# A change to a kernel

A Trainium2 kernel in Tile for eight cores. Each change is traced through the code before it is run; then its result is given, and at the end why.

## The inputs

From the reference program:

~~~python
kernel_name = 'mk_sandwich_d1_jaxref_r8_ef7f6a'
~~~

The reference program's inputs, by name, type and shape, before any split over the cores:

~~~text
L0_attn_hidden_states: bfloat16 [2, 2048, 256]
L0_attn_Wqkv: bfloat16 [4096, 256]
L0_attn_bqkv: bfloat16 [4096]
L0_attn_Wz: bfloat16 [2048, 256]
L0_attn_bz: bfloat16 [2048]
L0_attn_Wb: bfloat16 [16, 256]
L0_attn_bb: bfloat16 [16]
L0_attn_Wa: bfloat16 [16, 256]
L0_attn_ba: bfloat16 [16]
L0_attn_conv_w: bfloat16 [4096, 4]
L0_attn_conv_b: bfloat16 [4096]
L0_attn_dt_bias: bfloat16 [16]
L0_attn_A_log: bfloat16 [16]
L0_attn_norm_w: bfloat16 [128]
L0_attn_Wout: bfloat16 [256, 2048]
L0_attn_bout: bfloat16 [256]
L0_ffn_sw1: bfloat16 [128, 256]
L0_ffn_swg: bfloat16 [128, 256]
L0_ffn_sw2: bfloat16 [256, 128]
L0_ffn_rw1: bfloat16 [16, 128, 64]
L0_ffn_rwg: bfloat16 [16, 128, 64]
L0_ffn_rw2: bfloat16 [16, 64, 128]
L0_ffn_Wg: bfloat16 [16, 256]
L0_ffn_Wdown: bfloat16 [64, 256]
L0_ffn_Wup: bfloat16 [256, 64]
L0_ffn_biases: bfloat16 [16]
~~~

## The kernel

This version passes the check below. Parts that the changes do not touch are left out, as marked.

~~~python
import numpy as np
import concourse.bass as bass
from concourse import mybir
DT = mybir.dt
F32, F16, BF16 = DT.float32, DT.float16, DT.bfloat16
AF = mybir.ActivationFunctionType
ALU = mybir.AluOpType
AX = mybir.AxisListType
GROUPS = [list(range(8))]
NC = 16
G4 = ("core_b", "hbm")
def input_shard_spec():
    return {
        "L0_attn_Wz": (G4, None),
        "L0_attn_bz": (G4,),
        "L0_attn_Wb": (G4, None),
        "L0_attn_bb": (G4,),
        "L0_attn_Wa": (G4, None),
        "L0_attn_ba": (G4,),
        "L0_attn_dt_bias": (G4,),
        "L0_attn_A_log": (G4,),
        "L0_attn_Wout": (None, G4),
    }
def _table():
    p = np.arange(128)[:, None]
    f = np.arange(128)[None, :]
# ... lines 27 to 50 left out
    for h in range(4):
        ex[h, 32 * h:32 * h + 16] = 1.0
        ex[4 + h, 32 * h + 16:32 * h + 32] = -1.0
    return np.ascontiguousarray(
        np.concatenate([ident] + cols + [nst, i32, ex, mneg, sel.reshape(128, 1024)], axis=1)
    )
def kernel(tc, ins, outs):
    nc = tc.nc
    A = {k[len("L0_attn_"):]: v for k, v in ins.items() if k.startswith("L0_attn_")}
    Fi = {k[len("L0_ffn_"):]: v for k, v in ins.items() if k.startswith("L0_ffn_")}
    out = outs[0]
    V, S, PE, P, SY = nc.vector, nc.scalar, nc.tensor, nc.gpsimd, nc.sync
# ... lines 63 to 73 left out
    with es:
        cp = es.enter_context(tc.sbuf_pool(name="const", bufs=1))
        ps = es.enter_context(tc.psum_pool(name="ps", bufs=1))
        def ptile0(tag, shape, dtype=F32):
            bufs = {"A": 1, "B": 3, "C": 1, "D": 1, "O": 1, "F": 1}[tag]
            return ps.tile(shape, dtype, name="ps" + tag, tag=tag, bufs=bufs)
        ptile = ptile0
        rot = [0]
        def rtile(shape, dtype=F32):
            rot[0] += 1
            return ptile0("CDFO"[rot[0] % 4], shape, dtype)
        cnt = [0]
        def evac(o, i):
            cnt[0] += 1
            if cnt[0] % 2:
                V.tensor_copy(o, i)
            else:
                S.activation(o, i, AF.Copy)
        B4 = [128, 4, 128]
        id16 = cp.tile([128, 128], F16, name="id16")
        idb = cp.tile([128, 128], BF16, name="idb")
        mneg = cp.tile(B4, F16, name="mneg")
        nst = cp.tile([128, 32], F16, name="nst")
        i32 = cp.tile([128, 32], F16, name="i32")
        ones_b = cp.tile([128, 128], BF16, name="ones_b")
        ones_h = cp.tile([128, 128], F16, name="ones_h")
        sel16 = cp.tile([16, 8, 128], F16, name="sel16")
        epst = cp.tile([128, 4], F32, name="epst")
        mhalf = cp.tile([128, 4], F32, name="mhalf")
        V.memset(epst[:, 0:1], 1e-5)
        V.memset(epst[:, 1:2], 1e-6)
        V.memset(epst[:, 2:3], 1.0)
        V.memset(mhalf[:], -0.5)
        V.memset(ones_b[:], 1.0)
        V.memset(ones_h[:], 1.0)
        bp = es.enter_context(tc.sbuf_pool(name="big", bufs=1))
        qk = bp.tile([128, 4, 2048], F16, name="qk")
        Kt = bp.tile([128, NC, 2, 128], F16, name="Kt")
        hT = bp.tile([128, 2, 4 + 2048], F16, name="hT")
        WTv = bp.tile([128, 2, 4, 512], F16, name="WTv")
        WzT = bp.tile([128, 2, 512], F16, name="WzT")
        gcol = bp.tile([128, NC, 4], F32, name="gcol")
        ecol = bp.tile([128, NC, 4], F16, name="ecol")
        gend = bp.tile([128, 4, NC], F32, name="gend")
        WoT = bp.tile([128, 4, 256], F16, name="WoT")
        nqe = bp.tile([128, NC, 2], F32, name="nqe")
        rw1T = bp.tile([128, 8, 128], BF16, name="rw1T")
        rwgT = bp.tile([128, 8, 128], BF16, name="rwgT")
        rw2T = bp.tile([128, 8, 128], BF16, name="rw2T")
        sw1T = bp.tile([128, 2, 128], BF16, name="sw1T")
        swgT = bp.tile([128, 2, 128], BF16, name="swgT")
        sw2T = bp.tile([128, 256], BF16, name="sw2T")
        WgT = bp.tile([128, 2, 16], BF16, name="WgT")
        WdT = bp.tile([128, 2, 128], BF16, name="WdT")
        WupT = bp.tile([64, 256], BF16, name="WupT")
        idAB = bp.tile([128, 2, 128], F16, name="idAB")
        xo = bp.tile([128, 4, 256], BF16, name="xo")
        boutr = bp.tile([1, 256], BF16, name="boutr")
        bias_b = bp.tile([128, 16], BF16, name="bias_b")
        with tc.sbuf_pool(name="p1", bufs=1, side="right") as p1, tc.sbuf_pool(name="p1w", bufs=2, side="right") as pw2:
            WTq = p1.tile([128, 2, 4, 512], F16, name="WTq")
            scol = p1.tile([128, 1], F32, name="scol")
            WabT = p1.tile([128, 2, 128], F16, name="WabT")
            idt = p1.tile([128, 334], F32, name="idt")
            idf = idt[:, 0:128]
            mcol = [idt[:, 128 + i:129 + i] for i in range(14)]
            set6 = S.preload_act_table_set("natural_log_exp_and_others")
            with tc.sbuf_pool(name="p0", bufs=1) as p0, tc.sbuf_pool(name="p0w", bufs=3) as pw:
                xb = p0.tile([128, NC, 256], BF16, name="xb")
# ... lines 143 to 150 left out
                W8 = p0.tile([8, 256], BF16, name="W8")
                c8 = p0.tile([8, 3], BF16, name="c8")
                Wn = p0.tile([128, 12, 256], BF16, name="Wn")
                cw = p0.tile([128, 8, 4], BF16, name="cw")
                cb = p0.tile([128, 8], BF16, name="cb")
                bq = p0.tile([128, 12], BF16, name="bq")
# ... lines 157 to 170 left out
                tab = p0.tile([128, 128], F32, name="tab")
                tabs = p0.tile([16, 1024], F32, name="tabs")
                SY.dma_start(out=tab[:], in_=table[:, 334:462])
                SY.dma_start(out=tabs[:], in_=table[0:16, 462:1486])
                Wo = p0.tile([128, 2, 512], BF16, name="Wo")
                SY.dma_start(out=Wo[:], in_=A["Wout"][:, :].rearrange("(c p) d -> p c d", p=128))
                nw = p0.tile([128, 1], BF16, name="nw")
                SY.dma_start(out=nw[:], in_=A["norm_w"][:].unsqueeze(1))
                f1 = p0.tile([128, 16, 64], BF16, name="f1")
                fg = p0.tile([128, 16, 64], BF16, name="fg")
                f2 = p0.tile([128, 8, 128], BF16, name="f2")
# ... lines 182 to 184 left out
                s1 = p0.tile([128, 256], BF16, name="s1")
                sg = p0.tile([128, 256], BF16, name="sg")
                s2 = p0.tile([128, 2, 128], BF16, name="s2")
                wg = p0.tile([16, 256], BF16, name="wg")
                wd = p0.tile([128, 256], BF16, name="wd")
                wu = p0.tile([128, 2, 64], BF16, name="wu")
# ... lines 191 to 197 left out
                SY.dma_start(out=boutr[:], in_=A["bout"][:].unsqueeze(0))
                SY.dma_start(out=bias_b[:], in_=Fi["biases"][:].unsqueeze(0).to_broadcast([128, 16]))
                abf = p0.tile([128, 2, 128], F32, name="abf")
                SY.dma_start(out=abf[:], in_=abt[bass.ds((pid // 4) * 128, 128), :].rearrange("p (a b) -> p a b", a=2))
                SY.dma_start(out=xo[:], in_=xflat[bass.ds(brow + g * 128, 1664), :].rearrange("(r q) d -> q r d", q=128)[:, 0:13:4, :])
                V.tensor_copy(id16[:], idf)
                msel = p1.tile([128, 4], BF16, name="msel")
                V.tensor_copy(msel[:], idt[:, 134:138])
                V.memset(hT[:, :, 0:4], 0.0)
                mv = p0.tile([128, NC, 2], F32, name="mv")
                rs = p0.tile([128, NC], F32, name="rs")
                nb = p0.tile([128, NC], F32, name="nb")
                for i in range(4):
                    for c in range(4 * i, 4 * i + 4):
                        st = pw.tile([128, 6], F32, name="st")
                        V.bn_stats(st[:], xb[:, c, :])
                        V.bn_aggr(mv[:, c, :], st[:])
                    sl = slice(4 * i, 4 * i + 4)
                    S.activation(rs[:, sl], mv[:, sl, 1], AF.Ln, bias=epst[:, 0:1])
                    S.activation(rs[:, sl], rs[:, sl], AF.Exp, scale=-0.5)
                    V.scalar_tensor_tensor(nb[:, sl], mv[:, sl, 0], -1.0, rs[:, sl], ALU.mult, ALU.mult)
                    V.tensor_scalar(nb[:, sl], nb[:, sl], 1.0, None, ALU.add)
                    hps = [ptile("B", B4, F16) for _ in range(2)]
                    for c in range(4 * i, 4 * i + 4):
                        h = pw.tile([128, 256], F16, name="h")
                        if c % 2:
                            S.activation(h[:], xb[:, c, :], AF.Identity, scale=rs[:, c:c + 1], bias=nb[:, c:c + 1])
                        else:
                            V.tensor_scalar(h[:], xb[:, c, :], rs[:, c:c + 1], nb[:, c:c + 1], ALU.mult, ALU.add)
                        for hf in range(2):
                            PE.transpose(hps[hf][:, c % 4, :], h[:, 128 * hf:128 * hf + 128], id16[:])
                    for hf in range(2):
                        S.activation(hT[:, hf, 4 + 512 * i:4 + 512 * i + 512], hps[hf][:].rearrange("p a b -> p (a b)"), AF.Copy)
                exf = idt[0:8, 206:334]
                ex16 = p0.tile([8, 128], F16, name="ex16")
                V.tensor_copy(ex16[:], exf)
                r8 = p0.tile([8, 4], F32, name="r8")
                junk8 = p0.tile([8, 256], BF16, name="junk8")
                S.activation(junk8[:], W8[:], AF.Copy, accum_out=r8[:, 0:1])
                V.tensor_tensor(r8[:, 1:2], c8[:, 0:1], c8[:, 1:2], ALU.add)
                V.tensor_tensor(r8[:, 1:2], r8[:, 1:2], r8[:, 0:1], ALU.subtract)
                V.tensor_scalar(r8[:, 1:2], r8[:, 1:2], 1.0 / 256, None, ALU.mult)
                W8t = p0.tile([8, 256], F16, name="W8t")
                V.tensor_scalar(W8t[:], W8[:], r8[:, 1:2], None, ALU.add)
                S.activation(r8[:, 2:3], c8[:, 2:3], AF.Exp)
                V.tensor_scalar(r8[:, 2:3], r8[:, 2:3], idt[0:8, 133:134], None, ALU.mult)
                pt = ptile("C", [128, 4, 128])
                for hf in range(2):
                    PE.matmul(pt[:, hf, :], W8t[:, 128 * hf:128 * hf + 128], ex16[:], start=True, stop=True)
                PE.matmul(pt[:, 2, 0:1], exf, r8[:, 2:3], start=True, stop=True)
                V.tensor_copy(WabT[:], pt[:, 0:2, :])
                V.tensor_copy(scol[:], pt[:, 2, 0:1])
                Lb = p1.tile([128, 2048], BF16, name="Lb")
                Rb = p1.tile([128, 4, 2048], BF16, name="Rb")
                rmask = p1.tile([128, 512], F32, name="rmask")
                P.memset(rmask[:], 1.0)
                P.memset(rmask[:].rearrange("p (c t) -> p c t", t=128)[:, :, 0:1], 0.0)
                P.tensor_scalar(rmask[:], rmask[:], mcol[4], None, ALU.mult)
                rsw = p0.tile([128, 12], F32, name="rsw")
                cbf = p0.tile([128, 8], F32, name="cbf")
                Wt = p0.tile([128, 12, 256], F16, name="Wt")
                def wprep(ct0):
                    cs = slice(ct0, ct0 + 4)
                    for ct in range(ct0, ct0 + 4):
                        junk = pw.tile([128, 256], BF16, name="junk")
                        S.activation(junk[:], Wn[:, ct, :], AF.Copy, accum_out=rsw[:, ct:ct + 1])
                    V.tensor_tensor(rsw[:, cs], bq[:, cs], rsw[:, cs], ALU.subtract)
                    V.tensor_scalar(rsw[:, cs], rsw[:, cs], 1.0 / 256, None, ALU.mult)
                    for ct in range(ct0, ct0 + 4):
                        V.tensor_scalar(Wt[:, ct, :], Wn[:, ct, :], rsw[:, ct:ct + 1], None, ALU.add)
                    if ct0 == 8:
                        for hf in range(2):
                            pt = rtile(B4, F16)
                            for ct in range(4):
                                PE.transpose(pt[:, ct, :], Wt[:, 8 + ct, 128 * hf:128 * hf + 128], id16[:])
                            evac(WzT[:, hf, :], pt[:].rearrange("p a b -> p (a b)"))
                        return
                    V.tensor_scalar(cbf[:, cs], cb[:, cs], 1.0 / 256, None, ALU.mult)
                    for ct in range(ct0, ct0 + 4):
                        dg = pw.tile(B4, F16, name="dg")
                        P.tensor_tensor(dg[:], id16[:].unsqueeze(1).to_broadcast(B4), cw[:, ct, :].unsqueeze(2).to_broadcast(B4), ALU.mult)
                        db = pw.tile([128, 128], F16, name="db")
                        V.tensor_scalar(db[:], id16[:], cbf[:, ct:ct + 1], None, ALU.mult)
                        for hf in range(2):
                            pt = rtile(B4)
                            PE.matmul(pt[:], Wt[:, ct, 128 * hf:128 * hf + 128], dg[:], start=True, stop=False, skip_group_check=True)
                            PE.matmul(pt[:, 3, :], ones_h[:], db[:], start=False, stop=True, skip_group_check=True)
                            dst = WTq if ct < 4 else WTv
                            evac(dst[:, hf, :, 128 * (ct % 4):128 * (ct % 4) + 128], pt[:])
                wprep(0)
                gts = []
                for hv in range(4):
                    GA = pw2.tile([128, 512], F32, name="GA", bufs=4)
                    sp = pw2.tile([128, 512], F32, name="sp", bufs=4)
                    t0 = 4 + 512 * hv
                    pg = ptile("DF"[hv % 2], [128, 512])
                    for hf in range(2):
                        PE.matmul(pg[:], WabT[:, hf, :], hT[:, hf, t0:t0 + 512], start=hf == 0, stop=hf == 1)
                    S.activation(sp[:], pg[:], AF.Abs)
                    V.tensor_scalar(GA[:], pg[:], 0.0, None, ALU.max)
                    S.activation(sp[:], sp[:], AF.Exp, scale=-1.0)
                    lastg = S.activation(sp[:], sp[:], AF.Ln, bias=epst[:, 2:3])
                    gts.append((GA, sp))
                with tc.issue_after(lastg.ins):
                    for tt in range(4):
                        for ct in range(4):
                            pq = ptile("B", [128, 512])
                            n = 0
                            for k in range(4):
                                for hf in range(2):
                                    o = 4 + 512 * tt + k - 3
                                    PE.matmul(pq[:], WTq[:, hf, k, 128 * ct:128 * ct + 128], hT[:, hf, o:o + 512], start=n == 0, stop=n == 7)
                                    n += 1
                            lasts = S.activation(qk[:, ct, 512 * tt:512 * tt + 512], pq[:], AF.Silu)
                wprep(4)
                wprep(8)
                pce = ptile("A", [128, 2, 64])
                pc = pce[:, 0, :].rearrange("p (a b) -> p a b", b=4)
                pe = pce[:, 1, :].rearrange("p (a b) -> p a b", a=4)
                for hv in range(4):
                    GA, sp = gts[hv]
                    V.tensor_tensor(sp[:], GA[:], sp[:], ALU.add)
                    V.tensor_scalar(sp[:], sp[:], scol[:], None, ALU.mult)
                    Gc = GA
                    V.tensor_tensor_scan(Gc[:], rmask[:], sp[:], 0.0, ALU.mult, ALU.add)
                    Sr = pw2.tile([128, 512], BF16, name="Sr")
                    tb = pw2.tile([128, 512], BF16, name="tb")
                    hsl = slice(512 * hv, 512 * hv + 512)
                    V.tensor_copy(tb[:], Gc[:])
                    V.scalar_tensor_tensor(sp[:], tb[:], mcol[0], Gc[:], ALU.mult, ALU.add)
                    V.tensor_copy(tb[:], sp[:])
                    V.scalar_tensor_tensor(Sr[:], tb[:], mcol[1], sp[:], ALU.mult, ALU.add)
                    V.tensor_scalar(Lb[:, hsl], Sr[:], mcol[2], mcol[3], ALU.mult, ALU.add)
                    for h in range(4):
                        V.tensor_scalar(Rb[:, h, hsl], Sr[:], mcol[6 + h], mcol[10 + h], ALU.mult, ALU.add)
                    for c in range(4):
                        PE.matmul(pc[:, 4 * hv + c, :], Sr[:, 128 * c:128 * c + 128], msel[:], start=True, stop=True)
                    for h in range(4):
                        PE.matmul(pe[:, h, 4 * hv:4 * hv + 4], msel[:, h:h + 1].to_broadcast([128, 128]), Sr[:, 127:512:128], start=True, stop=True)
                V.tensor_copy(idb[:], idf)
                V.tensor_copy(idAB[:], abf[:])
                V.tensor_copy(mneg[:], tab[:].unsqueeze(1).to_broadcast(B4))
                V.tensor_copy(nst[:], idt[:, 142:174])
                V.tensor_copy(i32[:], idt[:, 174:206])
                V.tensor_copy(sel16[:].rearrange("p a b -> p (a b)"), tabs[:])
                nwf = p0.tile([128, 1], F32, name="nwf")
                V.tensor_copy(nwf[:], nw[:])
                for c in range(2):
                    pt = rtile(B4, BF16)
                    for h in range(4):
                        PE.transpose(pt[:, h, :], Wo[:, c, 128 * h:128 * h + 128], idb[:])
                    V.tensor_scalar(WoT[:, :, 128 * c:128 * c + 128], pt[:], nwf[:], None, ALU.mult)
                def tr_group(dst, srcs, kk=128):
                    pt = rtile([128, 4, 128], BF16)
                    for i, s in enumerate(srcs):
                        PE.transpose(pt[0:kk, i, 0:s.shape[0]], s, idb[0:s.shape[0], 0:s.shape[0]])
                    return pt
                for src, dst in ((f1, rw1T), (fg, rwgT)):
                    for q in range(2):
# ... lines 357 to 369 left out
                pt = tr_group(None, [wu[:, 0, :], wu[:, 1, :]], kk=64)
                evac(WupT[:].rearrange("p (a b) -> p a b", a=2), pt[0:64, 0:2, :])
            p3 = es.enter_context(tc.sbuf_pool(name="p3", bufs=1, reuse_waits="tile"))
            p3w = es.enter_context(tc.sbuf_pool(name="p3w", bufs=2, reuse_waits="tile"))
            PA = p3.tile([128, NC, 4, 2, 128], F16, name="PA")
            part2 = p3.tile([128, 4, 8, 256], F16, name="part2")
            XTs = [p3.tile([128, 8, 128], F16, name="XT%d" % i) for i in range(4)]
            N1s = [p3.tile([64, 8, 64], F16, name="N1%d" % i) for i in range(3)]
            for i in range(4):
                P.memset(XTs[i][:], 0.0)
            for i in range(3):
                P.memset(N1s[i][:], 0.0)
            with tc.issue_after(lasts.ins):
                lds = S.preload_act_table_set("natural_log_exp_and_others")
            with tc.issue_after(lds.ins):
                S.activation(gcol[:], pc, AF.Exp)
                S.activation(gend[:], pe, AF.Exp)
                for tt in range(4):
                    tsl = slice(512 * tt, 512 * tt + 512)
                    sq = p1.tile([128, 4, 512], BF16, name="sq")
                    V.tensor_tensor(sq[:], qk[:, :, tsl], qk[:, :, tsl], ALU.mult)
                    rl = p1.tile([128, 2, 512], F16, name="rl")
                    for ct in range(2):
                        pn = ptile("OD"[ct], [128, 512])
                        PE.matmul(pn[:], ones_b[:], sq[:, 2 + ct, :], start=True, stop=True)
                        S.activation(rl[:, ct, :], pn[:], AF.Ln, bias=epst[:, 1:2])
                    S.activation(rl[:], rl[:], AF.Exp, scale=-0.5)
                    V.tensor_tensor(qk[:, 2:4, tsl], qk[:, 2:4, tsl], rl[:], ALU.mult)
                    pn = ptile("F", [128, 4, 2])
                    for c in range(4):
                        for kh in range(2):
                            PE.matmul(pn[:, c, kh:kh + 1], sq[:, kh, 128 * c:128 * c + 128], ones_b[:, 0:1], start=True, stop=True)
                    V.tensor_scalar(nqe[:, 4 * tt:4 * tt + 4, :], pn[:], 1e-6, 1.28e-4, ALU.add, ALU.mult)
                    for c in range(4 * tt, 4 * tt + 4, 2):
                        pt = ptile("A", B4, F16)
                        for i in range(4):
                            PE.transpose(pt[:, i, :], qk[:, 2 + i % 2, 128 * (c + i // 2):128 * (c + i // 2) + 128], id16[:])
                        S.activation(Kt[:, c:c + 2, :, :].rearrange("p a b d -> p (a b) d"), pt[:], AF.Copy)
                    for c in range(4 * tt, 4 * tt + 4):
                        ts_ = slice(128 * c, 128 * c + 128)
                        gr = ptile("DF"[c % 2], [128, 2, 2, 128])
                        for kh in range(2):
                            PE.matmul(gr[:, kh, :, :], qk[:, 2 + kh, ts_], qk[:, kh::2, ts_], start=True, stop=True)
                        pd = ptile("B", B4)
                        PE.matmul(pd[:].rearrange("p a b -> p (a b)"), id16[:], mneg[:].rearrange("p a b -> p (a b)"), start=True, stop=False, skip_group_check=True)
                        PE.matmul(pd[:], Lb[:, ts_], Rb[:, :, ts_], start=False, stop=True, skip_group_check=True)
                        E = pw2.tile(B4, F16, name="E")
                        laste = S.activation(E[:], pd[:], AF.Exp)
                        P.tensor_copy(ecol[:, c, :], E[:, :, 127])
                        gs = pw2.tile([128, 2, 2, 128], F16, name="gs")
                        S.activation(gs[:], gr[:], AF.Copy)
                        for kh in range(2):
                            V.tensor_tensor(
                                PA[:, c, 2 * kh:2 * kh + 2, :, :],
                                gs[:, kh, :, :].unsqueeze(1).to_broadcast([128, 2, 2, 128]),
                                E[:, 2 * kh:2 * kh + 2, :].unsqueeze(2).to_broadcast([128, 2, 2, 128]),
                                ALU.mult,
                            )
        w2 = es.enter_context(tc.sbuf_pool(name="w2", bufs=2, side="right", reuse_waits="tile"))
        w3 = es.enter_context(tc.sbuf_pool(name="w3", bufs=5, side="right", reuse_waits="tile"))
        fp = es.enter_context(tc.sbuf_pool(name="ffn", bufs=1, side="right", reuse_waits="tile"))
        fw = es.enter_context(tc.sbuf_pool(name="ffw", bufs=2, side="right", reuse_waits="tile"))
        Vts, Zts, Xs, Wns, Dls, tqs = {}, {}, {}, {}, {}, {}
        done = set()
        def proj():
            for c in range(NC):
                while c >= 5 and ("out", c - 5) not in done:
                    yield
                with tc.issue_after(laste.ins):
                    pv = ptile("A", [128, 512])
                    n = 0
                    for k in range(4):
                        for hf in range(2):
                            o = 4 + 128 * c + k - 3
                            PE.matmul(pv[:], hT[:, hf, o:o + 128], WTv[:, hf, k, :], start=n == 0, stop=n == 7)
                            n += 1
                    Vts[c] = w3.tile([128, 512], F16, name="Vt")
                    S.activation(Vts[c][:], pv[:], AF.Silu)
                    yield
                    pz = ptile("A", [128, 512])
                    for hf in range(2):
                        PE.matmul(pz[:], hT[:, hf, 4 + 128 * c:132 + 128 * c], WzT[:, hf, :], start=hf == 0, stop=hf == 1)
                    Zts[c] = w3.tile([128, 512], F16, name="Zt")
                    S.activation(Zts[c][:], pz[:], AF.Silu)
                done.add(("proj", c))
                yield
        def inv(p):
# ... lines 457 to 460 left out
            XT, N1 = XTs[p % 4], N1s[p % 3]
            ip = p3w if p % 3 < 2 else w2
            BT = ip.tile(X8, F16, name="BT" + iv)
            for i in range(4):
                r = slice(32 * i, 32 * i + 32)
                P.tensor_tensor(
                    BT[r, :, :].rearrange("p (a b) s -> p a b s", a=2), PA[r, c0:c0 + 2, :, 1, r],
                    nst[r, :].unsqueeze(1).unsqueeze(1).to_broadcast([32, 2, 4, 32]), ALU.mult)
            YX = ip.tile([128, 2, 8, 32], F16, name="YX" + iv)
            P.tensor_tensor(YX[:, 1, :, :], BT[:], i32[:].unsqueeze(1).to_broadcast(X8), ALU.add)
            Bk = ip.tile(X8, F16, name="Bk" + iv)
            V.transpose(Bk[:].rearrange("p a b -> p (a b)"), BT[:].rearrange("p a b -> p (a b)"))
            yield
            pb = ptile("B", X8)
            for e in range(8):
                for i in range(4):
                    r = slice(32 * i, 32 * i + 32)
                    PE.matmul(pb[r, e, :], Bk[r, e, :], BT[r, e, :], start=True, stop=True, tile_position=(32 * i, 32 * i))
            S.activation(YX[:, 0, :, :], pb[:], AF.Copy)
            Bk = ip.tile(X8, F16, name="Bk" + iv)
            V.transpose(Bk[:].rearrange("p a b -> p (a b)"), YX[:, 0, :, :].rearrange("p a b -> p (a b)"))
            yield
            for rnd in range(3):
                pb = ptile("B", [128, 2, 8, 32])
                for e in range(8):
                    for i in range(4):
                        r = slice(32 * i, 32 * i + 32)
                        PE.matmul(pb[r, :, e, :], Bk[r, e, :], YX[r, :, e, :], start=True, stop=True, tile_position=(32 * i, 32 * i))
                YX2 = ip.tile([128, 2, 8, 32], F16, name="YX" + iv)
                S.activation(YX2[:, 0, :, :], pb[:, 0, :, :], AF.Copy)
                Bk = ip.tile(X8, F16, name="Bk" + iv)
                V.transpose(Bk[:].rearrange("p a b -> p (a b)"), YX2[:, 0, :, :].rearrange("p a b -> p (a b)"))
                V.tensor_tensor(YX2[:, 1, :, :], pb[:, 1, :, :], YX[:, 1, :, :], ALU.add)
                YX = YX2
                yield
            pb = ptile("B", X8)
            for e in range(8):
                for i in range(4):
                    r = slice(32 * i, 32 * i + 32)
                    PE.matmul(pb[r, e, :], Bk[r, e, :], YX[r, 1, e, :], start=True, stop=True, tile_position=(32 * i, 32 * i))
            X5 = ip.tile(X8, F16, name="X5" + iv)
            V.tensor_tensor(X5[:], pb[:], YX[:, 1, :, :], ALU.add)
            T3 = ip.tile(X8, F16, name="T3" + iv)
            V.transpose(T3[:].rearrange("p a b -> p (a b)"), X5[:].rearrange("p a b -> p (a b)"))
            for i in range(4):
                r = slice(32 * i, 32 * i + 32)
                V.tensor_copy(XT[r, :, r], X5[r, :, :])
            for i in range(2):
                r = slice(32 * i, 32 * i + 32)
                V.tensor_copy(N1[r, :, r], T3[r, :, :])
            yield
            pm = ptile("B", X8)
# ... lines 513 to 515 left out
            Mt = ip.tile(X8, F16, name="Mt" + iv)
            for b in (32, 96):
                S.activation(Mt[b:b + 32, :, :], pm[b:b + 32, :, :], AF.Copy)
            yield
            pn = ptile("B", X8)
            for e in range(8):
                PE.matmul(pn[32:64, e, :], X5[32:64, e, :], Mt[32:64, e, :], start=True, stop=True, tile_position=(32, 32))
                for b in (0, 64):
                    PE.matmul(pn[b:b + 32, e, :], Mt[b + 32:b + 64, e, :], X5[b + 32:b + 64, e, :], start=True, stop=True, tile_position=(b + 32, b))
            V.tensor_scalar(N1[32:64, :, 0:32], pn[32:64, :, :], -1.0, None, ALU.mult)
            for b in (64, 0):
                V.tensor_scalar(XT[b:b + 32, :, b + 32:b + 64], pn[b:b + 32, :, :], -1.0, None, ALU.mult)
            yield
            pl = ptile("B", [128, 8, 64])
            for e, (c, h) in enumerate(e8):
                PE.matmul(pl[64:128, e, :], PA[0:64, c, h, 1, 64:128], N1[:, e, :], start=True, stop=True, tile_position=(0, 64))
            M2 = ip.tile([128, 8, 64], F16, name="M2" + iv, bufs=1)
            S.activation(M2[64:128, :, :], pl[64:128, :, :], AF.Copy)
            yield
            for e in range(8):
# ... lines 536 to 538 left out
            for j in range(2):
                c = c0 + j
                Kb = Kt[:, c, :, :].unsqueeze(2).to_broadcast([128, 2, 2, 128])
                Kg = p3w.tile([128, 2, 2, 128], F16, name="Kg")
                P.tensor_tensor(Kg[:], Kb, gcol[:, c, :].rearrange("p (a b) -> p a b", a=2).unsqueeze(3).to_broadcast([128, 2, 2, 128]), ALU.mult)
                pw_ = ptile("B", B4)
                for h in range(4):
                    PE.matmul(pw_[:, h, :], Kg[:, h // 2, h % 2, :], XT[:, 4 * j + h, :], start=True, stop=True)
                Wns[c] = p3w.tile(B4, F16, name="Wneg", bufs=5)
                S.activation(Wns[c][:], pw_[:], AF.Copy, scale=-1.0)
                Xs[c] = XT[:, 4 * j:4 * j + 4, :]
                done.add(("inv", c))
                yield
        def invs(p0_):
            for _ in range(4 * p0_):
                yield
            for p in range(p0_, 8, 3):
                while p >= 4 and ("st", 2 * (p - 4) + 1) not in done:
                    yield
                yield from inv(p)
        def states():
            state = None
            for c in range(NC):
                while ("inv", c) not in done or ("proj", c) not in done:
                    yield
                while c >= 2 and ("o", c - 2) not in done:
                    yield
                ts_ = slice(128 * c, 128 * c + 128)
                X, Wn_ = Xs[c], Wns[c]
                Kb = Kt[:, c, :, :].unsqueeze(2).to_broadcast([128, 2, 2, 128])
                Kd = w2.tile([128, 2, 2, 128], F16, name="Kd")
                P.tensor_tensor(Kd[:], Kb, ecol[:, c, :].rearrange("p (a b) -> p a b", a=2).unsqueeze(3).to_broadcast([128, 2, 2, 128]), ALU.mult)
                pdl = ptile("C", B4)
                for h in range(4):
# ... lines 573 to 576 left out
                Dl = w2.tile(B4, F16, name="Dl")
                S.activation(Dl[:], pdl[:], AF.Copy)
                tq = None
                if state is not None:
                    pqs = ptile("D", B4)
                    for kh in range(2):
                        PE.matmul(pqs[:, 2 * kh:2 * kh + 2, :], qk[:, kh, ts_], state[:, 2 * kh:2 * kh + 2, :], start=True, stop=True)
                    tq = w2.tile(B4, F16, name="tq")
                    V.tensor_tensor(tq[:], pqs[:], gcol[:, c, :].unsqueeze(2).to_broadcast(B4), ALU.mult)
                Dls[c], tqs[c] = Dl, tq
                yield
                if c < NC - 1:
# ... lines 589 to 591 left out
                    Sn = w2.tile(B4, F16, name="Sn")
                    if state is None:
                        V.tensor_copy(Sn[:], pS[:])
                    else:
                        for h in range(4):
                            V.scalar_tensor_tensor(Sn[:, h, :], state[:, h, :], gend[:, h, c:c + 1], pS[:, h, :], ALU.mult, ALU.add)
# ... lines 598 to 601 left out
        def outs_():
            for c in range(NC):
# ... lines 604 to 608 left out
                O = w2.tile(B4, F16, name="O")
                if tqs[c] is None:
                    V.tensor_copy(O[:], po[:])
                else:
                    V.tensor_tensor(O[:], po[:], tqs[c][:], ALU.add)
                done.add(("o", c))
                ss = w2.tile([128, 4], F32, name="ss", bufs=3)
                o2 = w2.tile(B4, F16, name="o2", bufs=1)
                for h in range(4):
                    S.activation(o2[:, h, :], O[:, h, :], AF.Square, accum_out=ss[:, h:h + 1])
                V.scalar_tensor_tensor(
                    ss[:].rearrange("p (a b) -> p a b", a=2), ss[:].rearrange("p (a b) -> p a b", a=2), 1.0 / 128,
                    nqe[:, c, :].unsqueeze(2).to_broadcast([128, 2, 2]), ALU.mult, ALU.add)
                P.tensor_tensor(ss[:], ss[:], mhalf[:], ALU.pow)
                sss[c] = ss
                yield
                og = w2.tile(B4, F16, name="og")
# ... lines 626 to 628 left out
                for h in range(4):
                    PE.transpose(pt[:, h, :], og[:, h, :], id16[:])
                oT = w2.tile(B4, F16, name="oT")
                S.activation(oT[:], pt[:], AF.Copy)
                yield
                pp = ptile("O", [128, 256])
                for h in range(4):
                    PE.matmul(pp[:], oT[:, h, :], WoT[:, h, :], start=h == 0, stop=h == 3)
                for d in range(2):
                    S.activation(part2[:, c // 4, 4 * d + c % 4, :], pp[:], AF.Copy)
                done.add(("out", c))
                yield
        y3 = fp.tile([128, 3, 256], BF16, name="y3")
        def stats(src):
            st = fw.tile([128, 6], F32, name="stf")
            V.bn_stats(st[:], src)
            mvt = fw.tile([128, 2], F32, name="mvt")
            V.bn_aggr(mvt[:], st[:])
            r = fw.tile([128, 1], F32, name="rst")
            P.tensor_scalar(r[:], mvt[:, 1:2], 1e-5, None, ALU.add)
            P.tensor_tensor(r[:], r[:], mhalf[:, 0:1], ALU.pow)
            return mvt[:, 0:1], r[:]
        def ffn(rnd):
            last = rnd == 3
            def ptile(tag, shape, dtype=F32):
                return ptile0(tag if last else "F", shape, dtype)
            rc = fp.tile([128, 8, 256], F16, name="rc", bufs=2)
            P.tensor_copy(rc[:, 0, 0:1], sss[4 * rnd + 3][:, 0:1])
# ... lines 657 to 663 left out
            pa = ptile("A", [128, 256])
            for s_ in range(8):
                PE.matmul(pa[:], idAB[:, s_ // 4, :], rc[:, s_, :], start=s_ == 0, stop=False)
            PE.matmul(pa[:], ones_b[0:1, :], boutr[:], start=False, stop=True)
            m, r = stats(pa[:])
            if last:
# ... lines 670 to 676 left out
            x1 = fw.tile([128, 256], F32, name="x1")
# ... lines 678 to 681 left out
            x2 = fw.tile([128, 256], F16, name="x2")
            V.tensor_scalar(x2[:], x1[:], m, r, ALU.subtract, ALU.mult)
            pt = ptile("B", [128, 2, 128], F16)
            for hf in range(2):
                PE.transpose(pt[:, hf, :], x2[:, 128 * hf:128 * hf + 128], id16[:])
            xT = fw.tile([128, 2, 128], F16, name="xT")
            V.tensor_copy(xT[:], pt[:])
            yield
            pr = ptile("B", [128, 16])
            for hf in range(2):
                PE.matmul(pr[:], xT[:, hf, :], WgT[:, hf, :], start=hf == 0, stop=hf == 1)
            pr_s = fw.tile([128, 16], F32, name="pr_s")
            V.tensor_scalar(pr_s[:], pr[:], -80.0, None, ALU.max)
            S.activation(pr_s[:], pr_s[:], AF.Exp, scale=-1.0)
            pxl = ptile("C", [128, 128])
            for hf in range(2):
                PE.matmul(pxl[:], WdT[:, hf, :], xT[:, hf, :], start=hf == 0, stop=hf == 1)
            xl = fw.tile([128, 128], F16, name="xl")
            S.activation(xl[:], pxl[:], AF.Copy)
            yws = []
            def experts(qh):
                ehs = []
                for j in range(2):
                    js = slice(64 * j, 64 * j + 64)
                    pg = ptile("C", B4)
                    for q in range(4):
                        PE.matmul(pg[:, q, :], rwgT[js, 4 * qh + q, :], xl[js, :], start=True, stop=True)
                    er = fw.tile(B4, F16, name="er", bufs=2)
                    S.activation(er[:], pg[:], AF.Relu)
                    pf_ = ptile("B", B4)
                    for q in range(4):
                        PE.matmul(pf_[:, q, :], rw1T[js, 4 * qh + q, :], xl[js, :], start=True, stop=True)
                    eh = fw.tile(B4, F16, name="eh", bufs=1)
                    V.tensor_tensor(eh[:], pf_[:], er[:], ALU.mult)
                    eh2 = fw.tile(B4, F16, name="eh2", bufs=4)
# ... lines 717 to 724 left out
            def weigh(qh):
                yw = fw.tile([128, 2, 4, 64], F16, name="yw", bufs=2)
                V.tensor_tensor(
                    yw[:], yws[qh][:],
                    wt[:, 8 * qh:8 * qh + 8].rearrange("p (q j) -> p j q", j=2).unsqueeze(3).to_broadcast([128, 2, 4, 64]),
                    ALU.mult)
                yws[qh] = yw
            V.tensor_scalar(pr_s[:], pr_s[:], 1.0, None, ALU.add)
            pb = fw.tile([128, 16], F32, name="pb")
            V.reciprocal(pb[:], pr_s[:])
            sel = fw.tile([128, 16], F32, name="sel")
            V.tensor_tensor(sel[:], pb[:], bias_b[:], ALU.add)
            rep = fw.tile([128, 16], F32, name="rep")
            m8 = fw.tile([128, 8], F32, name="m8")
# ... lines 739 to 742 left out
            sm = fw.tile([128, 1], F32, name="sm")
            V.tensor_reduce(sm[:], pb[:], AX.X, ALU.add)
            V.reciprocal(sm[:], sm[:])
            wt = fw.tile([128, 16], F32, name="wt")
# ... lines 747 to 751 left out
            psh = ptile("A", [128, 2, 128])
# ... lines 753 to 755 left out
            shr = fw.tile([128, 128], F16, name="shr")
            S.activation(shr[:], psh[:, 1, :], AF.Relu)
            shh = fw.tile([128, 128], F16, name="shh")
# ... lines 759 to 764 left out
            pacc = ptile("F", [128, 128])
# ... lines 766 to 771 left out
            acc = fw.tile([64, 128], F16, name="acc")
            V.tensor_copy(acc[:], pacc[0:64, :])
            pf = ptile("A", [128, 256])
# ... lines 775 to 777 left out
            yo = fw.tile([128, 256], F32, name="yo")
# ... lines 779 to 782 left out
            y = fw.tile([128, 256], BF16, name="y")
# ... lines 784 to 786 left out
            for b in range(2):
                (SY, S)[b].dma_start(
                    out=out[b, 512 * rnd:512 * rnd + 512, :].rearrange("(r p) d -> p r d", p=128),
                    in_=ev[:, 4 * b:4 * b + 4, :])
        def gather(ev, src, after):
            P.tensor_copy(ev[:, 0, 0:1], after)
            with tc.collective(replica_groups=GROUPS, shared_outs=[ev], sems=1) as cc:
                (recv,) = cc.sems
                inc = cc.remote_dma_broadcast_einops(ev, src, remote_sem=recv, repeat="R p f -> S p R f")
                cc.wait_inc(recv, inc, acquire=[ev])
        def ffns(r0):
            for r in range(r0, 4, 2):
                while ("out", 4 * r + 3) not in done or (r > 1 and ("ffn", r - 2) not in done) or (r > 0 and ("a2a", r - 1) not in done):
                    yield
                yield from ffn(r)
                done.add(("ffn", r))
                yield
# ... lines 804 to 812 left out
~~~

## The check

Each version is built for the chip and then run in the instruction-level simulator with its race detector on. The run must end, and the outputs must be finite and agree with the reference within bounds. A version can fail by a data race, a semaphore race, a deadlock, NaN or inf, wrong values, a read of memory that it has not written, or a refusal by the build. The simulator fills memory that was never written with NaN and refuses most reads of bytes that still belong to an earlier tile. Tile gives a tile its slot at its first write; tiles of one tag take their slots in the order in which the code first writes them, while other ready work may be reordered; a deadlock over slots is found when the kernel is built.

## Change 1, to the kernel above

~~~diff
--- before.py
+++ after.py
@@ -298,17 +298,54 @@
                     S.activation(sp[:], sp[:], AF.Exp, scale=-1.0)
                     lastg = S.activation(sp[:], sp[:], AF.Ln, bias=epst[:, 2:3])
                     gts.append((GA, sp))
+                def qkproj(tt, ct):
+                    pq = ptile("B", [128, 512])
+                    n = 0
+                    for k in range(4):
+                        for hf in range(2):
+                            o = 4 + 512 * tt + k - 3
+                            PE.matmul(pq[:], WTq[:, hf, k, 128 * ct:128 * ct + 128], hT[:, hf, o:o + 512], start=n == 0, stop=n == 7)
+                            n += 1
+                    return S.activation(qk[:, ct, 512 * tt:512 * tt + 512], pq[:], AF.Silu)
+                def knorm(tt):
+                    tsl = slice(512 * tt, 512 * tt + 512)
+                    sq = pw2.tile([128, 2, 512], BF16, name="sq")
+                    V.tensor_tensor(sq[:], qk[:, 2:4, tsl], qk[:, 2:4, tsl], ALU.mult)
+                    rl = pw2.tile([128, 2, 512], F16, name="rl")
+                    for ct in range(2):
+                        pn = ptile("A", [128, 512])
+                        PE.matmul(pn[:], ones_b[:], sq[:, ct, :], start=True, stop=True)
+                        rlf = pw2.tile([128, 512], F32, name="rlf")
+                        S.activation(rlf[:], pn[:], AF.Identity, bias=epst[:, 1:2])
+                        P.tensor_tensor(rl[:, ct, :], rlf[:], mhalf[:, 0:1].to_broadcast([128, 512]), ALU.pow)
+                    V.tensor_tensor(qk[:, 2:4, tsl], qk[:, 2:4, tsl], rl[:], ALU.mult)
+                def ktr(tt):
+                    for c in range(4 * tt, 4 * tt + 4, 2):
+                        pt = ptile("A", B4, F16)
+                        for i in range(4):
+                            PE.transpose(pt[:, i, :], qk[:, 2 + i % 2, 128 * (c + i // 2):128 * (c + i // 2) + 128], id16[:])
+                        S.activation(Kt[:, c:c + 2, :, :].rearrange("p a b d -> p (a b) d"), pt[:], AF.Copy)
+                def qnorm(tt):
+                    tsl = slice(512 * tt, 512 * tt + 512)
+                    sq = pw2.tile([128, 2, 512], BF16, name="sq")
+                    S.activation(sq[:], qk[:, 0:2, tsl], AF.Square)
+                    pn = ptile("A", [128, 4, 2])
+                    for c in range(4):
+                        for kh in range(2):
+                            PE.matmul(pn[:, c, kh:kh + 1], sq[:, kh, 128 * c:128 * c + 128], ones_b[:, 0:1], start=True, stop=True)
+                    V.tensor_scalar(nqe[:, 4 * tt:4 * tt + 4, :], pn[:], 1e-6, 1.28e-4, ALU.add, ALU.mult)
                 with tc.issue_after(lastg.ins):
                     for tt in range(4):
-                        for ct in range(4):
-                            pq = ptile("B", [128, 512])
-                            n = 0
-                            for k in range(4):
-                                for hf in range(2):
-                                    o = 4 + 512 * tt + k - 3
-                                    PE.matmul(pq[:], WTq[:, hf, k, 128 * ct:128 * ct + 128], hT[:, hf, o:o + 512], start=n == 0, stop=n == 7)
-                                    n += 1
-                            lasts = S.activation(qk[:, ct, 512 * tt:512 * tt + 512], pq[:], AF.Silu)
+                        qkproj(tt, 2)
+                        qkproj(tt, 3)
+                        knorm(tt)
+                    for tt in range(4):
+                        qkproj(tt, 0)
+                        lasts = qkproj(tt, 1)
+                        ktr(tt)
+                        if tt:
+                            qnorm(tt - 1)
+                    qnorm(3)
                 wprep(4)
                 wprep(8)
                 pce = ptile("A", [128, 2, 64])
@@ -329,7 +366,7 @@
                     V.scalar_tensor_tensor(Sr[:], tb[:], mcol[1], sp[:], ALU.mult, ALU.add)
                     V.tensor_scalar(Lb[:, hsl], Sr[:], mcol[2], mcol[3], ALU.mult, ALU.add)
                     for h in range(4):
-                        V.tensor_scalar(Rb[:, h, hsl], Sr[:], mcol[6 + h], mcol[10 + h], ALU.mult, ALU.add)
+                        (V if h < 3 else P).tensor_scalar(Rb[:, h, hsl], Sr[:], mcol[6 + h], mcol[10 + h], ALU.mult, ALU.add)
                     for c in range(4):
                         PE.matmul(pc[:, 4 * hv + c, :], Sr[:, 128 * c:128 * c + 128], msel[:], start=True, stop=True)
                     for h in range(4):
@@ -385,29 +422,9 @@
                 S.activation(gcol[:], pc, AF.Exp)
                 S.activation(gend[:], pe, AF.Exp)
                 for tt in range(4):
-                    tsl = slice(512 * tt, 512 * tt + 512)
-                    sq = p1.tile([128, 4, 512], BF16, name="sq")
-                    V.tensor_tensor(sq[:], qk[:, :, tsl], qk[:, :, tsl], ALU.mult)
-                    rl = p1.tile([128, 2, 512], F16, name="rl")
-                    for ct in range(2):
-                        pn = ptile("OD"[ct], [128, 512])
-                        PE.matmul(pn[:], ones_b[:], sq[:, 2 + ct, :], start=True, stop=True)
-                        S.activation(rl[:, ct, :], pn[:], AF.Ln, bias=epst[:, 1:2])
-                    S.activation(rl[:], rl[:], AF.Exp, scale=-0.5)
-                    V.tensor_tensor(qk[:, 2:4, tsl], qk[:, 2:4, tsl], rl[:], ALU.mult)
-                    pn = ptile("F", [128, 4, 2])
-                    for c in range(4):
-                        for kh in range(2):
-                            PE.matmul(pn[:, c, kh:kh + 1], sq[:, kh, 128 * c:128 * c + 128], ones_b[:, 0:1], start=True, stop=True)
-                    V.tensor_scalar(nqe[:, 4 * tt:4 * tt + 4, :], pn[:], 1e-6, 1.28e-4, ALU.add, ALU.mult)
-                    for c in range(4 * tt, 4 * tt + 4, 2):
-                        pt = ptile("A", B4, F16)
-                        for i in range(4):
-                            PE.transpose(pt[:, i, :], qk[:, 2 + i % 2, 128 * (c + i // 2):128 * (c + i // 2) + 128], id16[:])
-                        S.activation(Kt[:, c:c + 2, :, :].rearrange("p a b d -> p (a b) d"), pt[:], AF.Copy)
                     for c in range(4 * tt, 4 * tt + 4):
                         ts_ = slice(128 * c, 128 * c + 128)
-                        gr = ptile("DF"[c % 2], [128, 2, 2, 128])
+                        gr = ptile("DFCO"[c % 4], [128, 2, 2, 128])
                         for kh in range(2):
                             PE.matmul(gr[:, kh, :, :], qk[:, 2 + kh, ts_], qk[:, kh::2, ts_], start=True, stop=True)
                         pd = ptile("B", B4)
@@ -417,7 +434,10 @@
                         laste = S.activation(E[:], pd[:], AF.Exp)
                         P.tensor_copy(ecol[:, c, :], E[:, :, 127])
                         gs = pw2.tile([128, 2, 2, 128], F16, name="gs")
-                        S.activation(gs[:], gr[:], AF.Copy)
+                        if c % 2:
+                            V.tensor_copy(gs[:], gr[:])
+                        else:
+                            S.activation(gs[:], gr[:], AF.Copy)
                         for kh in range(2):
                             V.tensor_tensor(
                                 PA[:, c, 2 * kh:2 * kh + 2, :, :],
~~~

### Trace

1. The diff, hunk by hunk.
 - Hunk 1a: adds `qkproj`, tag B (3 banks), which writes `qk`.
 - Hunk 1b: adds `knorm`, with `sq`, `rl`, `rlf` in `pw2` (bufs 2) and tag A. It rewrites `qk[:, 2:4]`.
 - Hunk 1c: adds `ktr`, tag A, which writes `Kt`.
 - Hunk 1d: adds `qnorm`, with `sq` and tag A, which writes `nqe`.
 - Hunk 1e: the projections run K first, then Q; `lasts` is now `qkproj(3, 1)`.
 - Hunk 2: `Rb[:, 3, hsl]` moves from V to P.
 - Hunk 3: removes the old norm block, with `p1` tiles `sq` and `rl` and tags O, D, F, A. `gr` rotates over "DFCO".
 - Hunk 4: odd `gs` copies move to V.

2. `qkproj`: does it cover every (tt, ct) once? The first loop gives ct 2 and 3 for tt 0..3; the second gives ct 0 and 1. That is 16 tiles. For tt=0, k=0, `o` = 1 and the slice 1:513 lies in `hT`; for tt=3, k=3, `o` = 1540 and the end is 2052, the width of `hT`. Each group has `start` at n=0 and `stop` at n=7 in its own bank. `lasts` is the last Silu of `qkproj` in program order. Covered.

3. `knorm`, values. `sq` squares `qk[:, 2:4]`, and `sq[:, ct, :]` replaces the old index `2 + ct`, which matches the narrower tile. `ones_b` sums over 128 partitions, Identity adds `epst[:, 1:2]` (1e-6), and P raises to `mhalf` = -0.5. Formerly exp(-0.5·ln(x + 1e-6)), so the result is the same. Could the base be negative or zero? It is a sum of squares plus 1e-6, so at most 1000 comes out, which fits F16.

4. Operands in `knorm`. GpSimd reads `rlf` (SBUF) and `mhalf` (SBUF) and writes `rl` (SBUF); the PSUM read is by ScalarE. The Trainium skill's PSUM page bars GpSimd from PSUM, and this obeys it. `mhalf` is memset in the constants section before any use. `ALU.pow` on P already serves `ss`. Legal as printed.

5. `ktr` and `qnorm`: is K normalised before the transpose? All four `knorm` calls precede the first `ktr` in program order, and `ktr(tt)` reads `qk[:, 2:4]`, so a tracked dependence holds. `qnorm` reads raw Q, `qk[:, 0:2, tsl]`, which nothing normalises; `sq[:, kh, ...]` has two planes for kh 0 and 1. Calls are qnorm(0), (1), (2) at tt=1..3, then qnorm(3), so all 16 columns of `nqe` are written. Its constants are unchanged.

6. Tag A has one bank. Could a tile be held while its release depends on a later A? Each of `knorm`, `ktr` and `qnorm` evacuates its bank by S or V without needing another A. The last is qnorm(3), before `pce`. `pce` is held until `gcol` and `gend`, and the old A transposes that followed them are gone. `proj` takes A after both reads. No cycle.

7. The `issue_after(lastg.ins)` block adds edges only on ScalarE to an earlier instruction, so P's pow and V's work are free to follow their data. The `sq` tag is written four times by `knorm` and four by `qnorm`, same shape and dtype; two slots recycle after matmuls that wait on nothing later. No deadlock there.

8. Hunk 2: `Rb[:, h, hsl]` for h=0..2 on V and h=3 on P are disjoint bytes. `Sr` and `mcol` are SBUF. The matmul with `Rb[:, :, ts_]` depends on both writers, and the Tile framework emits both waits.

9. Hunks 3 and 4: `gr` is 512 F32, one bank, with C and O at one bank each. Their earlier `rtile` users are evacuated, and `states` and `outs_` come later. The V copy reads PSUM and writes F16 to SBUF, legal.

10. Space. Does growth matter? Removed from `p1`: `sq` 4096 + `rl` 2048 = 6144 bytes. Added to `pw2`: 2·(2048 + 2048 + 2048) = 12288. Net +6144 per partition. The tight point is where `p3` and `p3w` open while `p1` and `p1w` are still open.

11. In bytes, with small tiles padded to 32.
 - `const`: 4288.
 - `big`: 57712 (qk 16384, hT 8208, Kt and WTv 8192 each, the rest 16736).
 - `p1` now: WTq 8192, Rb 16384, Lb 4096, rmask 2048, idt 1344, WabT 512, scol and msel 64 = 32640.
 - `p1w` now: GA 8192, sp 8192, Sr, tb, E, gs 2048 each, new 12288 = 36864.
 - `p3`: PA 32768, part2 16384, XT 8192, N1 3072 = 60416.
 - `p3w`: two `inv` sets of 8192 (BT, Bk, X5, T3, Mt 1024 each, YX 2048, M2 1024), Kg 2048, Wneg 5120 = 23552.

12. Sum: 4288 + 57712 + 32640 + 36864 + 60416 + 23552 = 215472. The Trainium skill's SBUF page gives 224 KiB active less 16 KiB of descriptor scratch, about 208 KiB = 212992. The new total exceeds it by 2480. The passing version, 6144 less, is 209328 and fits with 3664 to spare, so the sum agrees with the code that passes.

13. What could undo the sum? The definition of `iv` is left out; the count assumes a separate tag set per `p % 3`. Also `p3w` tiles are written only after `p1` closes, so an allocator that sized the pool by live tiles would not clash. Yet `ip = p3w if p % 3 < 2 else w2` moves the third set out to a pool opened after `p1`, which fits a `p3w` reserved beside `p1`. Unseen tiles could only add.

14. Weighing: dataflow, slots, banks and engine operands all close. The one open finding is SBUF space at the point where `p3w` lies beside the grown `p1w`, over by 2480 bytes. It would be met at build, before any run. The forecast is a refusal for lack of space, with doubt resting on pool reservation and the unseen `iv`.

Verdict before the run: the build refuses it (chance of passing: 36 in 100).

### Result

The version was refused by the build.

~~~text
ValueError: Not enough space for pool "p3w" with 23 kb per partition, max_allocated=0 in MemoryType.SB. There was 20.40625 kb per partition left
Pool allocated at kernel.py:457
~~~

## Trying a fix

Steps 10 to 12 found it. The message's 23 kb is step 11's 23552 bytes for `p3w`; the 20.40625 kb left is 20896, so 2656 bytes are missing, 176 more than step 12 had. One slot fewer for `rl` and `rlf` frees 4096.

~~~diff
--- before.py
+++ after.py
@@ -312,9 +312,9 @@
                     sq = pw2.tile([128, 2, 512], BF16, name="sq")
                     V.tensor_tensor(sq[:], qk[:, 2:4, tsl], qk[:, 2:4, tsl], ALU.mult)
-                    rl = pw2.tile([128, 2, 512], F16, name="rl")
+                    rl = pw2.tile([128, 2, 512], F16, name="rl", bufs=1)
                     for ct in range(2):
                         pn = ptile("A", [128, 512])
                         PE.matmul(pn[:], ones_b[:], sq[:, ct, :], start=True, stop=True)
-                        rlf = pw2.tile([128, 512], F32, name="rlf")
+                        rlf = pw2.tile([128, 512], F32, name="rlf", bufs=1)
                         S.activation(rlf[:], pn[:], AF.Identity, bias=epst[:, 1:2])
                         P.tensor_tensor(rl[:, ct, :], rlf[:], mhalf[:, 0:1].to_broadcast([128, 512]), ALU.pow)
~~~

The right side shrinks by 4096 bytes, leaving 24992 for the 23552 that `p3w` wants, 1440 to spare. Each second `rlf` write waits for the pow on P, and each new `rl` for the multiply on V; neither reader needs a later tile of those tags, so no slot cycle arises. The remaining doubt is a later fault, in the reordered norm or the rotated `gr` banks, that the refusal hid. Chance of passing: 85 in 100.

The patched version passed the check.

The run confirms that the build accepts the smaller pool and that the change's other hunks pass together, none tested alone; the patched version was not run on a chip. The patch cures the shortage, and `sq` keeps both slots. It gives up the second slots of `rl` and `rlf`: "Each second `rlf` write" should read every `rlf` write after the first. No other printed place needs mending.

## Why change 1 failed

The rule that decides the case comes from the message: a pool must fit in what the pools still open leave. The Trainium skill's SBUF page, with about 208 KiB usable per partition, agrees to within a few hundred bytes.

Before the change, the norm block's `sq` and `rl` lay in `p1` with one slot each, 6144 bytes in all. That left 27040 bytes where `p3w` opens, 3488 more than it needs.

On a chip. The build refuses this version, so no program exists and nothing reaches a chip.

The trace in hindsight. The forecast was right, by the right cause. Steps 10 to 12 decided it: the net growth of 6144, which comes from the diff, is more than the shortage that the build reported.

Step 12, "exceeds it by 2480", is false: the message gives 23552 − 20896 = 2656. Step 14 repeats the 2480. Step 12's "3664 to spare" is false too: 27040 − 23552 = 3488. Of the 176 bytes missing, 16 come from step 11's `hT` of 8208, which rounds to 8224 at 32 bytes; no printed line explains the other 160, which may lie in left-out lines or in a limit that is not exactly 212992.

Step 13's doubt about pool reservation is settled: `p3w` is reserved beside the open `p1w`. The sizes behind `iv` and `X8` rested on left-out lines and were guessed; the 23 kb bears the guess out.

The patched version passed, so the dataflow, bank and slot findings of steps 2 to 9, which the refusal had left untested, met no objection from the check when taken together.

To carry over. When a change moves work into a multi-buffered pool, multiply each new tag by `bufs`, subtract the tiles removed, and add up every pool still open where each later pool is opened; here 6144 bytes met 3488 to spare.
